# A change to a kernel

A Trainium2 kernel in raw Bass for eight cores. Each change is traced through the code before it is run; then its result is given, and at the end why.

## The inputs

The reference program's inputs, by name, type and shape, before any split over the cores:

~~~text
x: float32 [8, 64, 256, 4]
x_txt: int32 [8, 77]
L0_tok_Wq_w: float32 [64, 64]
L0_tok_Wq_b: float32 [64]
L0_tok_Wk_w: float32 [64, 64]
L0_tok_Wk_b: float32 [64]
L0_tok_Wv_w: float32 [64, 64]
L0_tok_Wv_b: float32 [64]
L0_tok_w_bias: float32 [256, 256]
L0_tok_out_w: float32 [256, 256]
L0_tok_out_b: float32 [256]
L0_tok_ln_g: float32 [256]
L0_tok_ln_b: float32 [256]
L0_tok_local_mask: bool [256, 256]
L0_txt_emb_table: float32 [50257, 64]
L0_txt_conv_w: float32 [3, 64, 64]
L0_txt_conv_b: float32 [64]
L0_txt_spos0: float32 [64, 64]
L0_txt_spos1: float32 [64, 64]
L0_attn_q_proj_weight: float32 [256, 256]
L0_attn_k_proj_weight: float32 [256, 256]
L0_attn_v_proj_weight: float32 [256, 256]
L0_attn_o_proj_weight: float32 [256, 256]
L0_ffn_w_gate: int32 [768, 256]
L0_ffn_w_up: int32 [768, 256]
L0_ffn_w_down: int32 [256, 768]
~~~

## The kernel

This version passes the check below. Parts that the changes do not touch are left out, as marked.

~~~python
from contextlib import ExitStack
import numpy as np
import concourse.bass as bass
from concourse import mybir
CORES = 8
F, L, H4 = 64, 256, 4
MODEL = H4 * F
T = 77
S = L + T
HEADS, HD = 16, 16
HIDDEN = 768
P = 128
CH = MODEL // P
HC = HIDDEN // P
TILES = [(0, P), (P, P), (2 * P, T)]
QT = S // 3
QTE = QT + QT % 2
QW = [S, S - P, T]
QOFF = [0, S, 2 * S - P]
PW = sum(QW)
SB = -(-S // 32)
# ... lines 22 to 28 stand in the diff
BIG = 256.0
BY_TENSOR = (0, 1, 3, 5)
FIRST = {1: [("W", 0, 0), ("W", 0, 1), ("W", 1, 0), ("W", 1, 1)], 6: [("F", 2, 0)], 7: [("V", 1, 0)]}
BETWEEN = {1: [("Q", 3, 0)], 2: [("Q", 5, 0)],
           3: [("W", 2, 0)], 5: [("V", 0, 1), ("V", 0, 2)], 7: [("V", 1, 1), ("V", 1, 2)]}
AFTER = {1: [("K", 3, 0)], 2: [("K", 5, 0)], 3: [("W", 2, 1)], 4: [("V", 0, 0)]}
def _step(i):
    units = [("T", i - 2, 0)] if i >= 2 else []
    units += [("M", i, 1)] + FIRST.get(i, []) + [("X", i - 1, 0)]
    if i >= 2:
        units += [("T", i - 2, 1)]
# ... lines 40 to 46 left out
UNITS += [("T", 6, 0), ("X", 7, 0), ("T", 6, 1), ("V", 2, 0), ("T", 7, 0), ("V", 2, 1), ("T", 7, 1), ("V", 2, 2),
# ... lines 48 to 56 left out
def read_out(unit):
    kind, pr, f = unit
    return {"P": ("low_ready", 2 * pr + 2), "M": ("row_max", 2 * pr + f + 1),
            "T": ("exp_done", 3 * pr + 2 * f + 1)}[kind]
FFN_ORDER = (2, 0, 1)
def build(nc, x_mix, x_flat, tokens, pos, wkvq, wbt, maskt, outw, rows3,
          emb, convw, spos, wqkv_t, wo_t, select, shift_rows, wgu, wd, out):
    f32, bf16, f16 = mybir.dt.float32, mybir.dt.bfloat16, mybir.dt.float16
    i32, u8 = mybir.dt.int32, mybir.dt.uint8
    ALU, ACT, AX = mybir.AluOpType, mybir.ActivationFunctionType, mybir.AxisListType
    ctx = ExitStack()
    with ctx:
        def sb(name, shape, dt=f32):
            return ctx.enter_context(nc.sbuf_tensor(name, shape, dt))
        ident = sb("ident", [P, P])
# ... lines 72 to 77 left out
        resid = sb("resid", [P, 3, MODEL])
        tok_sb = sb("tok_sb", [T, 1], i32)
        pos_sb = sb("pos_sb", [T, F])
        emb_sb = sb("emb_sb", [T, F])
        conv_sb = sb("conv_sb", [F + 1, 3, F])
        spos_sb = sb("spos_sb", [P, F])
        xcT = sb("xcT", [F + 1, T + 2])
        selx = sb("selx", [T, 2, F])
        smx = sb("smx", [T, 2])
# ... lines 87 to 93 stand in the diff
        wb_sb = sb("wb_sb", [P, 2, L])
        mask_sb = sb("mask_sb", [P, 2, L], u8)
        wbm = sb("wbm", [P, 2, L])
        ew = sb("ew", [P, 2, L])
        outw_sb = sb("outw_sb", [P, CH, MODEL])
        rows_sb = sb("rows_sb", [P, 3, MODEL])
        ekv = sb("ekv", [P, 2, 2, MODEL])
        tq = sb("tq", [P, CH, L])
        sg = sb("sg", [P, CH, L])
        rden = sb("rden", [P, CH, L])
        gd = sb("gd", [P, CH, L])
        yT = sb("yT", [P, CH, L])
        hg = sb("hg", [P, 2, MODEL])
        st_m, mv_m, ve_m, rs_m = sb("st_m", [P, 2, 6]), sb("mv_m", [P, 2, 2]), sb("ve_m", [P, 2]), sb("rs_m", [P, 2])
        st_a, mv_a, ve_a, rs_a = sb("st_a", [P, 3, 6]), sb("mv_a", [P, 3, 2]), sb("ve_a", [P, 3]), sb("rs_a", [P, 3])
        st_f, mv_f, ve_f, rs_f = sb("st_f", [P, 3, 6]), sb("mv_f", [P, 3, 2]), sb("ve_f", [P, 3]), sb("rs_f", [P, 3])
        wqkv_sb = sb("wqkv_sb", [P, 3, CH, MODEL])
        wo_sb = sb("wo_sb", [P, 2, MODEL])
        sel_sb = sb("sel_sb", [P, 4, 4, P], f16)
        shift_sb = sb("shift_sb", [P, 1])
        xln = sb("xln", [P, 3, MODEL])
        xlnT = sb("xlnT", [P, CH, S])
        q_hi, q_lo, k_hi, k_lo = (sb(n, [P, CH, S], f16) for n in ("q_hi", "q_lo", "k_hi", "k_lo"))
# ... lines 117 to 125 left out
        scale = sb("scale", [P, SB * 32])
        oh = sb("oh", [P, GROUPS, S])
        xlnf = sb("xlnf", [P, 3, MODEL])
        xfh = sb("xfh", [P, CH, S], f16)
        xfl = sb("xfl", [P, CH, S], f16)
# ... lines 131 to 135 left out
        ost = sb("ost", [P, 3, MODEL])
        wgu_sb = sb("wgu_sb", [P, 2, CH, HIDDEN], f16)
        wd_sb = sb("wd_sb", [P, HC, MODEL], f16)
        ones = nc.const_aps.tensor(1.0, [P, 512], bf16)
        PAIRS = [ctx.enter_context(nc.psum_tensor(f"banks{i}", [P, 1024], f32)) for i in range(4)]
        bank = [PAIRS[i // 2][:, 512 * (i % 2):512 * (i % 2) + 512] for i in range(8)]
        VALUES = (bank[0][:, 0:MODEL], bank[1][:, 0:MODEL], bank[7][:, 0:MODEL])
        RES = (bank[2][:, 0:MODEL], bank[5][:, 0:MODEL], bank[6][:, 0:MODEL])
        def stack_bank(u):
            return {0: bank[2:4], 1: bank[4:6]}.get(u[1], (bank[7], bank[7]))["QK".index(u[0])]
# ... lines 146 to 161 stand in the diff
        mt_tr shifted st_mm exp_done selected pv_mm norm_steps normed joined oproj_mm resid_kept
        ffn_bn ffn_aggr ffn_eps ffn_rstd ffn_applied fxt_tr
        fx_hi fx_lo gate_mm up_mm tanh_done a_ready h_ready h_hi h_lo h_last h_hi_last h_lo_last
        down_mm final_ready out_stored""".split()
        names += [f"stacks_{pr}" for pr in range(HPAIRS) if pr not in BY_TENSOR]
        s = {n: ctx.enter_context(nc.semaphore(n)) for n in names}
        block = ctx.enter_context(nc.Block())
        @block.sync
# ... lines 170 to 186 stand in the diff
            sp.wait_ge(s["stack_consts"], 1)
            for pr in range(HPAIRS):
                if pr in BY_TENSOR:
                    continue
                c, row = pr // 4, 2 * HD * (pr % 4)
                for halved, parts in (("high_ready", ((QS, q_hi, (0, 1)), (KS, k_hi, (0, 2)))),
                                      ("low_ready", ((QS, q_lo, (2,)), (KS, k_lo, (1,))))):
                    for qk, (stack, src, slots) in enumerate(parts):
                        sp.wait_ge(s[halved], 2 * c + qk + 1)
                        for slot in slots:
                            sp.dma_start(stack[slot:P:4, pr, 0:S], src[row:row + 2 * HD, c, :]) \
                                .then_inc(s[f"stacks_{pr}"], 16)
            sp.wait_ge(s["final_ready"], 2)
            sp.dma_start(out[0:2 * P, :].rearrange("(t p) m -> p t m", t=2), ost[:, 0:2, :]) \
                .then_inc(s["out_stored"], 16)
            sp.wait_ge(s["final_ready"], 3)
            sp.dma_start(out[2 * P:S, :], ost[0:T, 2, :]).then_inc(s["out_stored"], 16)
            sp.wait_ge(s["out_stored"], 32)
# ... lines 205 to 211 stand in the diff
            g.memset(ident_h[:, :], 0.0).then_inc(s["consts_ready"], 1)
            pool.wait_ge(s["consts_ready"], 4)
            for m in (ident, identb, ident_h):
                g.affine_select(out=m[:, :], in_=m[:, :], compare_op=ALU.not_equal, fill=1.0, base=0,
                                pattern=[[-1, P]], channel_multiplier=1).then_inc(s["consts_ready"], 1)
            g.affine_select(out=causal[:, :], in_=causal[:, :], compare_op=ALU.is_ge, fill=MASKED, base=0,
                            pattern=[[-1, QT]], channel_multiplier=1).then_inc(s["consts_ready"], 1)
            pool.wait_ge(s["loaded_tok"], 16)
            g.indirect_dma_start(emb_sb[:, :], None, emb, bass.IndirectOffsetOnAxis(tok_sb[:, 0:1], 0)) \
                .then_inc(s["gathered"], 16)
            g.memset(nhalf[:, :], -0.5)
            g.memset(half[:, :], 0.5).then_inc(s["consts_ready"], 1)
            g.memset(V[:, :, :, :], 0.0).then_inc(s["zeros_ready"], 1)
            pool.wait_ge(s["zeros_ready"], 1)
# ... lines 226 to 252 stand in the diff
                    pool.wait_ge(s["mt_tr"], pr - 1)
                m = mx[0:QT, pr, :, :]
                hi, lo = (mhl[0:QT, pr % 2, :, :].rearrange("p t (e w) -> p t e w", e=2)[:, :, :, 3 + 4 * n]
                          for n in range(2))
                g.tensor_scalar(hi, m, -1.0 / BIG, None, ALU.mult).then_inc(s["maxima_ready"], 1)
                pool.wait_ge(s["maxima_ready"], 3 * pr + 1)
                g.tensor_scalar(mbig[0:QT, :, :], hi, BIG, None, ALU.mult).then_inc(s["maxima_ready"], 1)
                pool.wait_ge(s["maxima_ready"], 3 * pr + 2)
                g.tensor_tensor(lo, m, mbig[0:QT, :, :], ALU.add).then_inc(s["maxima_ready"], 1)
            for u in UNITS:
# ... lines 263 to 265 left out
                if kind != "T":
                    continue
                for kt in ((0,), (1, 2))[f]:
                    rows = TILES[kt][1]
                    pool.wait_ge(s["exp_done"], 3 * pr + kt + 1)
                    blk = probs[0:rows, pr, :, QOFF[kt]:QOFF[kt] + rows]
                    g.affine_select(out=blk, in_=blk, compare_op=ALU.is_ge, fill=0.0, base=0,
                                    pattern=[[0, 2], [1, rows]], channel_multiplier=-1).then_inc(s["selected"], 1)
            for n, t in enumerate(FFN_ORDER):
                inverse_root("ffn", t, n + 1, ve_f, rs_f)
            for c in range(HC - 1):
                pool.wait_ge(s["h_hi"], c + 1)
                g.tensor_tensor(hTl[:, c, :], hh[:, c % 2, :], hTh[:, c, :], ALU.subtract).then_inc(s["h_lo"], 1)
# ... lines 279 to 292 stand in the diff
            act.wait_ge(s["consts_ready"], 9)
# ... lines 294 to 315 stand in the diff
                a.copy(xlnT[:, :, t0:t0 + rows], XT[n][:, 0:CH * P].rearrange("p (c w) -> p c w", c=CH)[:, :, 0:rows]) \
                    .then_inc(s["xt_copied"], 1)
            def high_halves(pr):
                for qk, dst in enumerate((q_hi, k_hi)):
                    act.wait_ge(s["qk_mm"], 2 * pr + qk + 1)
                    a.copy(dst[:, pr, :], PAIRS[(0, 3)[pr]][:, 512 * qk:512 * qk + S]).then_inc(s["high_ready"], 1)
            def query_stack(pr, src):
                act.wait_ge(s["stack_mm"], 2 * BY_TENSOR.index(pr) + 1)
                a.copy(QS[:, pr, 0:S], src[:, 0:S]).then_inc(s["stacked"], 1)
            def key_stack(pr, src):
                act.wait_ge(s["stack_mm"], 2 * BY_TENSOR.index(pr) + 2)
                a.activation(KS[:, pr, 0:S], src[:, 0:S], ACT.Identity, bias=shift_sb[:, 0:1]).then_inc(s["stacked"], 1)
            def value_copies(t):
                act.wait_ge(s["v_mm"], t + 1)
                rows = TILES[t][1]
                for b in range(2):
                    last = a.copy(V[0:rows, t, :, :].rearrange("p (c b j) w -> p c b j w", b=2, j=4)
# ... lines 333 to 337 left out
            for u in UNITS:
# ... lines 339 to 347 left out
                elif kind == "T":
                    pair = PAIRS[place(u)]
                    act.wait_ge(s["st_mm"], 2 * pr + f + 1)
                    for kt in ((0,), (1, 2))[f]:
                        rows, off = TILES[kt][1], (0, 0, QW[1])[kt]
                        a.activation(probs[0:rows, pr, :, QOFF[kt]:QOFF[kt] + QW[kt]],
                                     pair[0:rows, :].rearrange("p (e w) -> p e w", e=2)[:, :, off:off + QW[kt]],
                                     ACT.Exp, scale=HD ** -0.5).then_inc(s["exp_done"], 1)
            for n, t in enumerate(FFN_ORDER):
                t0, rows = TILES[t]
                act.wait_ge(s["fxt_tr"], n + 1)
                a.copy(xfh[:, :, t0:t0 + rows], XFT[n][:, 0:CH * P].rearrange("p (c w) -> p c w", c=CH)[:, :, 0:rows]) \
                    .then_inc(s["fx_hi"], 1)
            act.wait_ge(s["ffn_applied"], len(TILES))
            for t, (_, rows) in enumerate(TILES):
                a.copy(resid[0:rows, t, :], RES[t][0:rows, :]).then_inc(s["resid_kept"], 1)
            for c in range(HC + 1):
                if c < HC:
# ... lines 366 to 368 left out
                    a.activation(tg[:, c % 2, :], GATE_UP[c % 2][0][:, 0:S], ACT.Tanh, scale=0.5 / 127.0) \
                        .then_inc(s["tanh_done"], 1)
                if 0 < c < HC:
                    act.wait_ge(s["h_ready"], c)
                    a.copy(hTh[:, c - 1, :], hh[:, (c - 1) % 2, :]).then_inc(s["h_hi"], 1)
            for n, r in enumerate(LAST):
                act.wait_ge(s["h_last"], n + 1)
                a.copy(hTh[:, HC - 1, r], hh[:, (HC - 1) % 2, r]).then_inc(s["h_hi_last"], 1)
# ... lines 377 to 389 stand in the diff
                v.tensor_tensor(ekv[:, t, 0, :].rearrange("p (h d) -> p h d", h=H4),
                                ekv[:, t, 1, :].rearrange("p (h d) -> p h d", h=H4),
# ... lines 392 to 428 stand in the diff
                def sums(self, t, src):
                    rows = TILES[t][1]
                    v.bn_stats(self.st[0:rows, t, :], src).then_inc(s[self.name + "_bn"], 1)
                def moments(self, t, count):
                    rows = TILES[t][1]
                    dve.wait_ge(s[self.name + "_bn"], count)
                    v.bn_aggr(self.mv[0:rows, t, :], self.st[0:rows, t, :]).then_inc(s[self.name + "_aggr"], 1)
                def add_eps(self, t, tiles):
                    rows = TILES[t][1]
                    dve.wait_ge(s[self.name + "_aggr"], tiles)
                    v.tensor_scalar(self.ve[0:rows, t:t + 1], self.mv[0:rows, t, 1:2], EPS, None, ALU.add) \
                        .then_inc(s[self.name + "_eps"], 1)
                def apply(self, t, count, src, dst):
                    rows = TILES[t][1]
                    dve.wait_ge(s[self.name + "_rstd"], count)
                    v.tensor_scalar(dst[0:rows, t, :], src, self.mv[0:rows, t, 0:1], self.rs[0:rows, t:t + 1],
                                    ALU.subtract, ALU.mult).then_inc(s[self.name + "_applied"], 1)
            mix = Norm("mix", st_m, mv_m, ve_m, rs_m)
            att = Norm("att", st_a, mv_a, ve_a, rs_a)
            ffn = Norm("ffn", st_f, mv_f, ve_f, rs_f)
            def mixed(t):
                return bank[1 + t][:, 0:MODEL]
            def gain(t):
                dve.wait_ge(s["mix_aggr"], t + 1)
                v.scalar_tensor_tensor(out=hg[:, t, :], in0=mixed(t), scalar=mv_m[:, t, 0:1], in1=rows_sb[:, 1, :],
                                       op0=ALU.subtract, op1=ALU.mult).then_inc(s["mix_gain"], 1)
            def shift(t):
                dve.wait_ge(s["mix_rstd"], t + 1)
                dve.wait_ge(s["mix_gain"], t + 1)
                v.scalar_tensor_tensor(out=resid[:, t, :], in0=hg[:, t, :], scalar=rs_m[:, t:t + 1],
# ... lines 459 to 490 stand in the diff
            t0, rows = TILES[2]
            dve.wait_ge(s["xt_tr"], 3)
            v.tensor_copy(xlnT[:, :, t0:t0 + rows],
                          XT[2][:, 0:CH * P].rearrange("p (c w) -> p c w", c=CH)[:, :, 0:rows]) \
                .then_inc(s["xt_copied_last"], 1)
            def low_halves(c):
                pair = PAIRS[(0, 3)[c]]
                for qk, (hi, lo) in enumerate(((q_hi, q_lo), (k_hi, k_lo))):
                    dve.wait_ge(s["high_ready"], 2 * c + qk + 1)
                    v.tensor_tensor(lo[:, c, :], pair[:, 512 * qk:512 * qk + S], hi[:, c, :], ALU.subtract) \
                        .then_inc(s["low_ready"], 1)
            def row_max(u, pair):
# ... lines 503 to 505 left out
                for t, off in (((0, 0), (1, QT)), ((2, 0),))[f]:
                    last = v.tensor_reduce(mx[0:QT, pr, t, :], both[:, :, off:off + QT * (t + 1)], axis=AX.X,
                                           op=ALU.max)
                last.then_inc(s["row_max"], 1)
            def shift_queries(pr):
                dve.wait_ge(s["mt_tr"], pr + 1)
                q3 = QS[:, pr, 0:S].rearrange("p (t w) -> p t w", t=3)
                v.tensor_tensor(q3, q3, MAXIMA.rearrange("p (t w) -> p t w", t=3)[:, :, 0:QT], ALU.add) \
# ... lines 514 to 517 left out
            def invert_sums(g):
                dve.wait_ge(s["norm_steps"], 3 * g + 1)
                v.reciprocal(denr[:, g % 2, :, g % 2],
                             denT[:, :].rearrange("p (b c) -> p b c", c=32)[:, :, HD * (1 - g % 2)]) \
                    .then_inc(s["norm_steps"], 1)
            def spread_inverses(g):
                dve.wait_ge(s["norm_steps"], 3 * g + 2)
                v.transpose(scale[:, :], denr[:, g % 2, :, :].unsqueeze(3).to_broadcast([P, SB, 2, HD])) \
                    .then_inc(s["norm_steps"], 1)
            def normalise(g):
                dve.wait_ge(s["norm_steps"], 3 * g + 3)
                for r in (slice(0, S),) if g < GROUPS - 1 else LAST_HEADS:
                    v.tensor_tensor(oh[:, g, r], scale[:, r], WV[g][:, r], ALU.mult).then_inc(s["normed"], 1)
            def join(g, r, count):
                dve.wait_ge(s["normed"], count)
                v.tensor_tensor(oh[:, g, r], oh[:, g, r], oh[:, g + 1, r], ALU.add).then_inc(s["joined"], 1)
            low_halves(0)
            dve.wait_ge(s["stack_mm"], 1)
            v.tensor_copy(QS[:, 0, 0:S], bank[2][:, 0:S]).then_inc(s["first_queries"], 1)
            for u in UNITS:
# ... lines 538 to 554 left out
                elif u == ("X", HPAIRS - 1, 0):
# ... lines 556 to 559 left out
                    join(0, slice(0, S), 2)
# ... lines 561 to 565 left out
            for n, r in enumerate(LAST_HEADS):
# ... lines 567 to 569 left out
            def ffn_sums(t, parts):
                dve.wait_ge(s["oproj_mm"], parts)
                ffn.sums(t, attended(t))
            def low_half(n):
                t0, rows = TILES[FFN_ORDER[n]]
                dve.wait_ge(s["fx_hi"], n + 1)
                v.tensor_tensor(xfl[:, :, t0:t0 + rows],
                                XFT[n][:, 0:CH * P].rearrange("p (c w) -> p c w", c=CH)[:, :, 0:rows],
                                xfh[:, :, t0:t0 + rows], ALU.subtract).then_inc(s["fx_lo"], 1)
            ffn_sums(2, 1)
            ffn.moments(2, 1)
            ffn_sums(0, 2)
            ffn.add_eps(2, 1)
            ffn.moments(0, 2)
            ffn_sums(1, 3)
            ffn.add_eps(0, 2)
            ffn.moments(1, 3)
            ffn.add_eps(1, 3)
            ffn.apply(2, 1, attended(2), xlnf)
            ffn.apply(0, 2, attended(0), xlnf)
            ffn.apply(1, 3, attended(1), xlnf)
# ... lines 591 to 593 left out
            for c in range(HC):
                gate, up = GATE_UP[c % 2]
                dve.wait_ge(s["tanh_done"], c + 1)
                v.scalar_tensor_tensor(out=ag[:, c % 2, :], in0=tg[:, c % 2, :], scalar=1.0, in1=gate[:, 0:S],
                                       op0=ALU.add, op1=ALU.mult).then_inc(s["a_ready"], 1)
# ... lines 599 to 602 left out
                for n, r in enumerate((slice(0, S),) if c < HC - 1 else LAST):
                    v.scalar_tensor_tensor(out=hh[:, c % 2, r], in0=ag[:, c % 2, r], scalar=HSCALE / (2 * 127.0 ** 2),
                                           in1=up[:, r], op0=ALU.mult, op1=ALU.mult) \
                        .then_inc(s["h_ready" if c < HC - 1 else "h_last"], 1)
            for n, r in enumerate(LAST):
                dve.wait_ge(s["h_hi_last"], n + 1)
                v.tensor_tensor(hTl[:, HC - 1, r], hh[:, (HC - 1) % 2, r], hTh[:, HC - 1, r], ALU.subtract) \
                    .then_inc(s["h_lo_last"], 1)
            for t, (_, rows) in enumerate(TILES):
                dve.wait_ge(s["down_mm"], t + 1)
                v.scalar_tensor_tensor(out=ost[0:rows, t, :], in0=DOWN[t][0:rows, 0:MODEL],
                                       scalar=1.0 / (127.0 * HSCALE), in1=resid[0:rows, t, :],
                                       op0=ALU.mult, op1=ALU.add).then_inc(s["final_ready"], 1)
        @block.tensor
        def _(pe):
            mm, tr = nc.tensor.matmul, nc.tensor.transpose
# ... lines 619 to 677 stand in the diff
            keep_warm(bank[4], WARM_NORM[0])
            def project(dst, qk, c, t0, cols):
                for kc in range(CH):
                    last = mm(dst[:, t0:t0 + cols], wqkv_sb[:, qk, kc, P * c:P * c + P], xlnT[:, kc, t0:t0 + cols],
                              start=(kc == 0), stop=(kc == CH - 1))
                return last
            def values(t, kc):
                t0, rows = TILES[t]
                dst = VALUES[t]
                last = mm(dst[0:rows, :], xlnT[:, kc, t0:t0 + rows], wqkv_sb[:, 2, kc, :], start=(kc == 0),
                          stop=(kc == CH - 1), skip_group_check=True)
                if kc == CH - 1:
                    last.then_inc(s["v_mm"], 1)
            pe.wait_ge(s["loaded_qkv"], 16)
            def columns(n):
                pe.wait_ge(s["att_applied"], n + 1)
                rows = TILES[n][1]
                for c in range(CH):
                    last = tr(XT[n][:, P * c:P * c + rows], xln[0:rows, n, P * c:P * c + P], ident[0:rows, 0:rows])
# ... lines 697 to 706 left out
            keep_warm(bank[5], WARM_NORM[1])
# ... lines 708 to 719 left out
            def stack(pr, qk, dst):
# ... lines 721 to 723 left out
                mm(dst[:, 0:S], sel_sb[:, pr % 4, 2 * qk, :], hi[:, c, :], start=True, stop=False)
                pe.wait_ge(s["low_ready"], 2 * c + qk + 1)
                mm(dst[:, 0:S], sel_sb[:, pr % 4, 2 * qk + 1, :], lo[:, c, :], start=False, stop=True) \
                    .then_inc(s["stack_mm"], 1)
            def scores_by_query(u, pair):
# ... lines 729 to 735 left out
                for n, (t, off) in enumerate((((0, 0), (1, QT)), ((2, 0),))[f]):
                    for e in range(2):
                        dst, r = pair[0:QT, 512 * e:512 * e + 512], slice(STK * e, STK * e + STK)
                        mm(dst[:, off:off + QT * (t + 1)], QS[r, pr, QT * t:QT * t + QT], KS[r, pr, 0:QT * (t + 1)],
                           start=(n == 0), stop=False, skip_group_check=True)
                for e in range(2):
                    dst = pair[0:QT, 512 * e:512 * e + S]
                    if f == 0:
                        at = dst.rearrange("p (b w) -> p b w", b=3)[:, 0:3:2, :]
                        mask = causal[0:QT, :].unsqueeze(1).to_broadcast([QT, 2, QT])
                    else:
                        at, mask = dst[:, 2 * QT:S], causal[0:QT, :]
                    last = mm(at, identb[0:QT, 0:QT], mask, start=False, stop=True, skip_group_check=True)
                last.then_inc(s["row_max_mm"], 1)
            def maxima_to_rows(u):
# ... lines 751 to 756 left out
                for t in range(3):
                    last = tr(MAXIMA[:, QTE * t:QTE * t + QT], mhl[0:QT, pr % 2, t, :],
                              ident_h[0:QT, 0:QT])
                last.then_inc(s["mt_tr"], 1)
            def scores_by_key(u, pair):
                _, pr, f = u
                pe.wait_ge(s["shifted"], pr + 1)
                for n, kt in enumerate(((0,), (1, 2))[f]):
                    t0, rows = TILES[kt]
                    for e in range(2):
                        r = slice(STK * e, STK * e + STK)
                        off = 512 * e + (0, 0, QW[1])[kt]
                        last = mm(pair[0:rows, off:off + QW[kt]], KS[r, pr, t0:t0 + rows], QS[r, pr, t0:S],
                                  start=(n == 0), stop=True, skip_group_check=True)
                last.then_inc(s["st_mm"], 1)
            def weighted_values(u):
                _, g, kt = u
                t0, rows = TILES[kt]
                pe.wait_ge(s["selected"], 3 * (2 * g + 1) + kt + 1)
                for j in range(4):
                    last = mm(WV[g][32 * j:32 * j + 32, t0:S], V[0:rows, kt, 4 * g + j, :],
                              probs[0:rows, 2 * g + j // 2, j % 2, QOFF[kt]:QOFF[kt] + QW[kt]],
                              start=(kt == 0), stop=(kt == len(TILES) - 1), skip_group_check=True)
                if kt == len(TILES) - 1:
                    last.then_inc(s["pv_mm"], 1)
            def residual_tokens(f):
                for t in ((0, 1), (2,))[f]:
                    rows = TILES[t][1]
                    mm(RES[t][0:rows, :], ident[0:rows, 0:rows], resid[0:rows, t, :], start=True, stop=False,
                       skip_group_check=True)
            def out_projection(g, f):
                pe.wait_ge(s["joined"], 3 - f if g else 1)
                for t in ((0, 1), (2,))[f]:
                    t0, rows = TILES[t]
                    last = mm(RES[t][0:rows, :], oh[:, g, t0:t0 + rows], wo_sb[:, g // 2, :], start=False,
# ... lines 792 to 797 left out
            for u in UNITS:
# ... lines 799 to 817 left out
                elif kind == "X":
                    maxima_to_rows(u)
                elif kind == "T":
# ... lines 821 to 835 left out
                elif kind == "F":
                    keep_warm(bank[6], pr)
# ... lines 838 to 846 left out
            keep_warm(bank[0], WARM_FFN)
            def ffn_columns(n):
# ... lines 849 to 851 left out
                for c in range(CH):
                    last = tr(XFT[n][:, P * c:P * c + rows], xlnf[0:rows, t, P * c:P * c + P], ident[0:rows, 0:rows])
                last.then_inc(s["fxt_tr"], 1)
            def first_chunk(n, x, halved):
                t0, rows = TILES[FFN_ORDER[n]]
                pe.wait_ge(s[halved], n + 1)
                for gu, done in enumerate(("gate_mm", "up_mm")):
                    for kc in range(CH):
                        last = mm(GATE_UP[0][gu][:, t0:t0 + rows], wgu_sb[:, gu, kc, 0:P], x[:, kc, t0:t0 + rows],
                                  start=(kc == 0 and x is xfh), stop=(kc == CH - 1 and x is xfl), skip_group_check=True)
# ... lines 862 to 864 left out
            keep_warm(bank[0], 1)
            ffn_columns(1)
            pe.wait_ge(s["loaded_ffw"], 32)
# ... lines 868 to 873 left out
            def ffn_product(dst, gu, c, name):
                for kc in range(CH):
                    for x in (xfh, xfl):
                        last = mm(dst[:, 0:S], wgu_sb[:, gu, kc, P * c:P * c + P], x[:, kc, :],
                                  start=(kc == 0 and x is xfh), stop=(kc == CH - 1 and x is xfl))
                last.then_inc(s[name], 1)
            for c in range(1, HC + 3):
# ... lines 881 to 889 left out
                if c >= 3:
                    k = c - 3
                    def down(x, t):
                        t0, rows = TILES[t]
                        return mm(DOWN[t][0:rows, 0:MODEL], x[:, k, t0:t0 + rows], wd_sb[:, k, :],
# ... lines 895 to 907 left out
def kernel(**inputs):
# ... lines 909 to 912 left out
    def halves(w):
        return w.T.reshape(-1, P, w.shape[0]).transpose(1, 0, 2)
    select = np.zeros((4, 2, HD, 4, 4, 2, HD, 4), np.float16)
    pairs, dims = np.arange(4)[:, None], np.arange(HD)[None, :]
    for which, slots in enumerate(((0, 1), (2,), (0, 2), (1,))):
# ... lines 918 to 920 left out
    shift_rows = np.zeros((2, HD, 4, 1), np.float32)
    shift_rows[:, 0, 3] = BIG
    shift_rows[:, 1, 3] = -1.0
    depth = F // 2
    angle = np.arange(T, dtype=np.float32)[:, None] * \
        (np.float32(1.0) / np.float32(2500) ** (np.arange(depth, dtype=np.float32)[None, :] / np.float32(depth)))
    pos = np.concatenate([np.sin(angle), np.cos(angle)], -1).astype(np.float32)
    conv = np.concatenate([x["L0_txt_conv_w"].transpose(1, 0, 2), np.zeros((1, 3, F), np.float32)], 0)
    conv[F, 2, :] = x["L0_txt_conv_b"]
    wo = x["L0_attn_o_proj_weight"].T.reshape(2, 2, 4, HD, MODEL).transpose(2, 1, 3, 0, 4)
    wkvq = np.concatenate([np.concatenate([x[f"L0_tok_W{n}_w"].T, x[f"L0_tok_W{n}_b"][None]], 0) for n in "kvq"], 1)
    shared = dict(
        pos=pos, wkvq=wkvq,
        wbt=halves(x["L0_tok_w_bias"]), maskt=halves(x["L0_tok_local_mask"]),
        outw=x["L0_tok_out_w"].reshape(CH, P, MODEL).transpose(1, 0, 2),
        rows3=np.broadcast_to(np.stack([x["L0_tok_out_b"], x["L0_tok_ln_g"], x["L0_tok_ln_b"]])[None],
                              (P, 3, MODEL)),
        emb=x["L0_txt_emb_table"], convw=conv,
        spos=np.concatenate([x["L0_txt_spos0"], x["L0_txt_spos1"]], 0),
        wqkv_t=np.stack([halves(x[f"L0_attn_{n}_proj_weight"]) for n in "qkv"], 1),
        wo_t=wo.reshape(P, 2, MODEL),
        select=select.reshape(P, 4, 4, P), shift_rows=shift_rows.reshape(P, 1),
        wgu=np.stack([halves(x["L0_ffn_w_gate"]), halves(x["L0_ffn_w_up"])], 1),
        wd=halves(x["L0_ffn_w_down"]),
# ... lines 945 to 951 stand in the diff
    nc = bacc.Bacc("TRN2", target_bir_lowering=False, num_devices=1)
    shared = {n: np.ascontiguousarray(a) for n, a in shared.items()}
    sent = [{f"in_{n}": a for n, a in shared.items()} for _ in range(CORES)]
    for core in range(CORES):
        sent[core].update({f"in_{n}": np.ascontiguousarray(a[core]) for n, a in own.items()})
    args = {}
# ... lines 958 to 960 left out
    args["out"] = nc.dram_tensor("out", (S, MODEL), mb.dt.float32, kind="ExternalOutput").ap()
    build(nc, **args)
    r = run_bass_kernel_spmd(nc, sent, core_ids=list(range(CORES)))
    return np.stack([r.results[core]["out"] for core in range(CORES)])
~~~

## The check

Each version is built for the chip and then run in the instruction-level simulator with its race detector on. The run must end, and the outputs must be finite and agree with the reference within bounds. A version can fail by a data race, a semaphore race, a deadlock, NaN or inf, wrong values, a read of memory that it has not written, or a refusal by the build. The simulator fills memory that was never written with NaN and refuses most reads of bytes that still belong to an earlier tile.

## Change 1, to the kernel above

~~~diff
--- before.py
+++ after.py
@@ -22,7 +22,7 @@
 EPS = 1e-5
 MASKED = -1e30
 HSCALE = 0.5
-WARM, WARM_NORM, WARM_FFN = 6, (10, 2), 7
+WARM, WARM_NORM, WARM_FFN = (3, 3, 2), (6, 2), 7
 HPAIRS = HEADS // 2
 STK = 64
 GROUPS = HEADS // 4
@@ -87,7 +87,7 @@
         ssum = sb("ssum", [T, 2])
         srec = sb("srec", [T, 2])
         selT = sb("selT", [P, T])
-        xs = sb("xs", [F + 1, H4, L])
+        xs = sb("xs", [F + 1, 2, H4, P])
         xf = sb("xf", [P, 2, MODEL])
         xfb = sb("xfb", [P, 2, MODEL])
         wkvq_sb = sb("wkvq_sb", [F + 1, 3 * F])
@@ -146,16 +146,17 @@
         WV = (bank[7], bank[7], bank[3], bank[4])
         MAXIMA = bank[6][:, 0:3 * QTE // 2].bitcast(f16)
         XFT = (bank[7], bank[4], bank[3])
+        DEN = ((bank[3], bank[7]), (bank[4], bank[6]))
         LAST = (slice(0, P), slice(P, S))
         LAST_HEADS = (slice(2 * P, S), slice(0, 2 * P))
         GATE_UP = (bank[0:2], bank[4:6])
         DOWN = (bank[2], bank[3], bank[6])
         XT = bank[3:6]
-        names = """loaded_tok loaded_x loaded_wkvq loaded_wb xfb_ready loaded_text loaded_xf loaded_rows
+        names = """loaded_tok loaded_x loaded_x_rest loaded_wkvq loaded_wb loaded_mask xfb_ready loaded_text loaded_xf loaded_rows
         loaded_outw loaded_qkv loaded_sel loaded_shift loaded_wo loaded_ffw consts_ready zeros_ready gathered
         dve_consts mix_consts ew_ready
-        kv_mm q_mm ek_ready ekv_ready tq_ready sg_ready den_mm num_mm den_inverse gate_by_den gate_last y_ready mixout_mm
-        mix_bn mix_aggr mix_eps mix_gain mix_rstd resid_ready text_step text_tr text_mm text_act
+        kv_mm q_mm ek_ready ekv_ready tq_ready sg_ready den_mm num_mm den_inverse gate_by_den y_ready mixout_mm
+        mix_bn mix_aggr mix_eps mix_gain mix_rstd resid_ready text_step text_shifted text_tr text_mm text_act
         att_bn att_aggr att_eps att_rstd att_applied
         xt_tr xt_copied xt_copied_last qk_mm high_ready low_ready stack_consts stack_mm first_queries stacked
         v_mm v_ready row_max_mm row_max maxima_ready
@@ -170,17 +171,16 @@
         def _(sp):
             def load(dst, src, name):
                 sp.dma_start(dst, src).then_inc(s[name], 16)
-            load(xs[0:F, :, :], x_mix, "loaded_x")
-            load(wkvq_sb[:, :], wkvq, "loaded_wkvq")
+            load(xs[0:F, 0, :, :], x_mix[:, 0, :, :], "loaded_x")
+            load(xs[0:F, 1, :, :], x_mix[:, 1, :, :], "loaded_x_rest")
             load(wb_sb[:, :, :], wbt, "loaded_wb")
-            load(mask_sb[:, :, :], maskt, "loaded_wb")
             load(xf[:, :, :], x_flat, "loaded_xf")
             load(rows_sb[:, :, :], rows3, "loaded_rows")
-            load(shift_sb[:, :], shift_rows, "loaded_shift")
             load(pos_sb[:, :], pos, "loaded_text")
             load(conv_sb[:, :, :], convw, "loaded_text")
+            load(shift_sb[:, :], shift_rows, "loaded_shift")
+            load(outw_sb[:, :, :], outw, "loaded_outw")
             load(spos_sb[:, :], spos, "loaded_text")
-            load(outw_sb[:, :, :], outw, "loaded_outw")
             load(wqkv_sb[:, :, :, :], wqkv_t, "loaded_qkv")
             load(sel_sb[:, :, :, :], select, "loaded_sel")
             load(wo_sb[:, :, :], wo_t, "loaded_wo")
@@ -205,7 +205,6 @@
         @block.gpsimd
         def _(pool):
             g = nc.gpsimd
-            pool.dma_start(tok_sb[:, :], tokens).then_inc(s["loaded_tok"], 16)
             g.memset(ident[:, :], 0.0).then_inc(s["consts_ready"], 1)
             g.memset(identb[:, :], 0.0).then_inc(s["consts_ready"], 1)
             g.memset(causal[:, :], 0.0).then_inc(s["consts_ready"], 1)
@@ -226,27 +225,35 @@
             for b in range(2):
                 g.memset(V.rearrange("p t (c b j) w -> p t c b j w", b=2, j=4)[:, :, :, b, :, HD * (1 - b)], 1.0) \
                     .then_inc(s["zeros_ready"], 1)
-            pool.wait_ge(s["loaded_xf"], 16)
-            pool.wait_ge(s["loaded_rows"], 16)
-            g.tensor_tensor(xfb[:, :, :], xf[:, :, :], rows_sb[:, 0:1, :].to_broadcast([P, 2, MODEL]), ALU.add) \
-                .then_inc(s["xfb_ready"], 1)
-            pool.wait_ge(s["sg_ready"], 1)
-            for n in range(3):
-                t, c = n // CH, n % CH
-                pool.wait_ge(s["den_inverse"], n + 1)
+            def biased_input(t):
+                pool.wait_ge(s["loaded_xf"], 16)
+                pool.wait_ge(s["loaded_rows"], 16)
+                g.tensor_tensor(xfb[:, t, :], xf[:, t, :], rows_sb[:, 0, :], ALU.add).then_inc(s["xfb_ready"], 1)
+            def gate(t, c):
+                pool.wait_ge(s["den_inverse"], CH * t + c + 1)
                 r = slice(P * t, P * t + P)
                 g.tensor_tensor(gd[:, c, r], rden[:, c, r], sg[:, c, r], ALU.mult).then_inc(s["gate_by_den"], 1)
-            pool.dma_start(wgu_sb[:, :, :, :], wgu).then_inc(s["loaded_ffw"], 16)
-            pool.dma_start(wd_sb[:, :, :], wd).then_inc(s["loaded_ffw"], 16)
             def inverse_root(name, t, count, ve, rs):
                 rows = TILES[t][1]
                 pool.wait_ge(s[name + "_eps"], count)
                 g.tensor_tensor(rs[0:rows, t:t + 1], ve[0:rows, t:t + 1], nhalf[0:rows, 0:1], ALU.pow) \
                     .then_inc(s[name + "_rstd"], 1)
-            for t in range(2):
-                inverse_root("mix", t, t + 1, ve_m, rs_m)
+            pool.wait_ge(s["sg_ready"], 1)
+            gate(0, 0)
+            gate(0, 1)
+            biased_input(0)
+            gate(1, 0)
+            gate(1, 1)
+            biased_input(1)
+            inverse_root("mix", 0, 1, ve_m, rs_m)
+            pool.wait_ge(s["text_step"], 2)
+            g.tensor_tensor(selx[:, :, :], resid[0:T, 2, :].rearrange("p (k w f) -> p k w f", k=2, w=2)[:, :, 0, :],
+                            smx[:, :].unsqueeze(2).to_broadcast([T, 2, F]), ALU.subtract).then_inc(s["text_shifted"], 1)
+            inverse_root("mix", 1, 2, ve_m, rs_m)
             for t in range(3):
                 inverse_root("att", t, t + 1, ve_a, rs_a)
+            pool.dma_start(wgu_sb[:, :, :, :], wgu).then_inc(s["loaded_ffw"], 16)
+            pool.dma_start(wd_sb[:, :, :], wd).then_inc(s["loaded_ffw"], 16)
             def split_max(pr):
                 pool.wait_ge(s["row_max"], 2 * pr + 2)
                 if pr >= 2:
@@ -279,14 +286,17 @@
         @block.scalar
         def _(act):
             a = nc.scalar
+            act.dma_start(wkvq_sb[:, :], wkvq).then_inc(s["loaded_wkvq"], 16)
+            act.dma_start(mask_sb[:, :, :], maskt).then_inc(s["loaded_mask"], 16)
+            act.dma_start(tok_sb[:, :], tokens).then_inc(s["loaded_tok"], 16)
             a.activation(wake[0:1, :], ones[0:1, 0:1], ACT.Exp).then_inc(s["ew_ready"], 1)
-            act.wait_ge(s["mix_consts"], 1)
-            a.activation(ew[:, :, :], wbm[:, :, :], ACT.Exp).then_inc(s["ew_ready"], 1)
             for t in range(2):
                 act.wait_ge(s["kv_mm"], t + 1)
                 a.activation(ekv[:, t, 1, :].rearrange("p (h d) -> p h d", h=H4),
                              bank[t].rearrange("p (h w d) -> p h w d", h=H4, w=2)[:, :, 0, :], ACT.Exp) \
                     .then_inc(s["ek_ready"], 1)
+            act.wait_ge(s["mix_consts"], 1)
+            a.activation(ew[:, :, :], wbm[:, :, :], ACT.Exp).then_inc(s["ew_ready"], 1)
             act.wait_ge(s["q_mm"], 1)
             a.activation(tq[:, :, :], bank[2].rearrange("p (c l) -> p c l", c=CH), ACT.Tanh, scale=0.5) \
                 .then_inc(s["tq_ready"], 1)
@@ -294,22 +304,24 @@
             act.wait_ge(s["tq_ready"], 1)
             a.activation(sg[:, :, :], tq[:, :, :], ACT.Identity, bias=half[:, 0:1], scale=0.5) \
                 .then_inc(s["sg_ready"], 1)
-            act.wait_ge(s["text_tr"], 1)
-            act.wait_ge(s["dve_consts"], 2)
-            a.copy(xcT[0:F, 2:T + 2], bank[6][0:F, 0:T]).then_inc(s["text_act"], 1)
             act.wait_ge(s["loaded_shift"], 16)
             act.wait_ge(s["dve_consts"], 4)
             a.activation(KS[:, 1:HPAIRS, :], QS[:, 1:HPAIRS, :], ACT.Identity, bias=shift_sb[:, 0:1]) \
                 .then_inc(s["stack_consts"], 1)
-            act.wait_ge(s["text_step"], 4)
+            act.wait_ge(s["text_tr"], 1)
+            act.wait_ge(s["dve_consts"], 2)
+            a.copy(xcT[0:F, 2:T + 2], bank[3][0:F, 0:T]).then_inc(s["text_act"], 1)
+            text = resid[0:T, 2, :].rearrange("p (k w f) -> p k w f", k=2, w=2)
+            act.wait_ge(s["text_mm"], 1)
+            a.copy(text[:, 1, 0, :], bank[7][0:T, 0:F]).then_inc(s["text_act"], 1)
+            act.wait_ge(s["text_shifted"], 1)
             a.activation(selx[:, :, :], selx[:, :, :], ACT.Exp).then_inc(s["text_act"], 1)
             act.wait_ge(s["text_tr"], 2)
             a.copy(selT[:, :], bank[6][:, P:P + T]).then_inc(s["text_act"], 1)
-            act.wait_ge(s["text_step"], 6)
+            act.wait_ge(s["text_step"], 4)
             act.wait_ge(s["text_mm"], 2)
             for k, src in enumerate((bank[7][0:T, F:2 * F], bank[6][0:T, L:L + F])):
-                a.activation(resid[0:T, 2, :].rearrange("p (k w f) -> p k w f", k=2, w=2)[:, k, 1, :], src, ACT.Copy,
-                             scale=srec[:, k:k + 1]).then_inc(s["text_act"], 1)
+                a.activation(text[:, k, 1, :], src, ACT.Copy, scale=srec[:, k:k + 1]).then_inc(s["text_act"], 1)
             for n in range(2):
                 t0, rows = TILES[n]
                 act.wait_ge(s["xt_tr"], n + 1)
@@ -377,13 +389,14 @@
         @block.vector
         def _(dve):
             v = nc.vector
-            v.memset(xs[F:F + 1, :, :], 1.0).then_inc(s["dve_consts"], 1)
+            v.memset(xs[F:F + 1, :, :, :], 1.0).then_inc(s["dve_consts"], 1)
             v.memset(xcT[0:F, 0:2], 0.0)
             v.memset(xcT[F:F + 1, :], 1.0).then_inc(s["dve_consts"], 1)
             v.memset(mhl[:, :, :, :], 0.0).then_inc(s["dve_consts"], 1)
             v.memset(QS[:, 1:HPAIRS, :], 0.0).then_inc(s["dve_consts"], 1)
             v.memset(denr[:, :, :, :], 0.0).then_inc(s["dve_consts"], 1)
-            dve.wait_ge(s["loaded_wb"], 32)
+            dve.wait_ge(s["loaded_wb"], 16)
+            dve.wait_ge(s["loaded_mask"], 16)
             v.tensor_tensor(wbm[:, :, :], wb_sb[:, :, :], mask_sb[:, :, :], ALU.mult).then_inc(s["mix_consts"], 1)
             for t in range(2):
                 dve.wait_ge(s["ek_ready"], t + 1)
@@ -392,37 +405,25 @@
                                 bank[t].rearrange("p (h w d) -> p h w d", h=H4, w=2)[:, :, 1, :],
                                 ALU.mult).then_inc(s["ekv_ready"], 1)
             xe_x1 = resid[0:T, 2, :].rearrange("p (k w f) -> p k w f", k=2, w=2)
+            def average(t):
+                r = slice(P * t, P * t + P)
+                dve.wait_ge(s["num_mm"], t + 1)
+                dve.wait_ge(s["gate_by_den"], CH * t + CH)
+                v.tensor_tensor(yT[:, :, r], gd[:, :, r],
+                                bank[(5, 0)[t]][:, 0:MODEL].rearrange("p (c l) -> p c l", c=CH), ALU.mult).then_inc(s["y_ready"], 1)
+            def invert(t, c):
+                dve.wait_ge(s["den_mm"], CH * t + c + 1)
+                v.reciprocal(rden[:, c, P * t:P * t + P], DEN[t][c][:, 0:P]) \
+                    .then_inc(s["den_inverse"], 1)
+            invert(0, 0)
+            invert(0, 1)
+            invert(1, 0)
             dve.wait_ge(s["loaded_text"], 48)
             dve.wait_ge(s["gathered"], 16)
             v.scalar_tensor_tensor(out=xe_x1[:, 0, 0, :], in0=emb_sb[:, :], scalar=float(F) ** 0.5, in1=pos_sb[:, :],
                                    op0=ALU.mult, op1=ALU.add).then_inc(s["text_step"], 1)
-            def average(t):
-                r = slice(P * t, P * t + P)
-                dve.wait_ge(s["num_mm"], t + 1)
-                dve.wait_ge(s["gate_by_den"], t + 2)
-                v.tensor_tensor(yT[:, :, r], gd[:, :, r],
-                                bank[(5, 0)[t]][:, 0:MODEL].rearrange("p (c l) -> p c l", c=CH), ALU.mult).then_inc(s["y_ready"], 1)
-            def invert(t, c):
-                v.reciprocal(rden[:, c, P * t:P * t + P], bank[3 + t][:, P * c:P * c + P]) \
-                    .then_inc(s["den_inverse"], 1)
-            dve.wait_ge(s["den_mm"], 1)
-            invert(0, 0)
-            invert(0, 1)
-            dve.wait_ge(s["den_mm"], 2)
-            invert(1, 0)
             average(0)
-            dve.wait_ge(s["text_mm"], 1)
-            v.tensor_copy(xe_x1[:, 1, 0, :], bank[7][0:T, 0:F]).then_inc(s["text_step"], 1)
             invert(1, 1)
-            dve.wait_ge(s["text_step"], 2)
-            v.tensor_reduce(smx[:, :], xe_x1[:, :, 0, :], axis=AX.X, op=ALU.max).then_inc(s["text_step"], 1)
-            dve.wait_ge(s["den_inverse"], 4)
-            v.tensor_tensor(gd[:, 1, P:L], rden[:, 1, P:L], sg[:, 1, P:L], ALU.mult).then_inc(s["gate_last"], 1)
-            dve.wait_ge(s["text_step"], 3)
-            v.tensor_tensor(selx[:, :, :], xe_x1[:, :, 0, :], smx[:, :].unsqueeze(2).to_broadcast([T, 2, F]),
-                            ALU.subtract).then_inc(s["text_step"], 1)
-            dve.wait_ge(s["gate_last"], 1)
-            average(1)
             class Norm:
                 def __init__(self, name, st, mv, ve, rs):
                     self.name, self.st, self.mv, self.ve, self.rs = name, st, mv, ve, rs
@@ -459,32 +460,35 @@
                                        in1=rows_sb[:, 2, :], op0=ALU.mult, op1=ALU.add).then_inc(s["resid_ready"], 1)
             dve.wait_ge(s["mixout_mm"], 1)
             mix.sums(0, mixed(0))
-            dve.wait_ge(s["text_act"], 2)
-            v.tensor_reduce(ssum[:, :], selx[:, :, :], axis=AX.X, op=ALU.add).then_inc(s["text_step"], 1)
             mix.moments(0, 1)
             mix.add_eps(0, 1)
-            dve.wait_ge(s["text_step"], 5)
-            v.reciprocal(srec[:, :], ssum[:, :]).then_inc(s["text_step"], 1)
+            average(1)
             gain(0)
+            dve.wait_ge(s["text_act"], 2)
+            v.tensor_reduce(smx[:, :], xe_x1[:, :, 0, :], axis=AX.X, op=ALU.max).then_inc(s["text_step"], 1)
+            shift(0)
             dve.wait_ge(s["mixout_mm"], 2)
             mix.sums(1, mixed(1))
-            mix.moments(1, 2)
-            shift(0)
-            mix.add_eps(1, 2)
             dve.wait_ge(s["resid_ready"], 1)
             att.sums(0, resid[:, 0, :])
+            mix.moments(1, 2)
+            att.moments(0, 1)
+            mix.add_eps(1, 2)
+            att.add_eps(0, 1)
             gain(1)
-            att.moments(0, 1)
+            dve.wait_ge(s["text_act"], 3)
+            v.tensor_reduce(ssum[:, :], selx[:, :, :], axis=AX.X, op=ALU.add).then_inc(s["text_step"], 1)
             shift(1)
-            att.add_eps(0, 1)
-            dve.wait_ge(s["text_act"], 5)
-            att.sums(2, resid[0:T, 2, :])
+            dve.wait_ge(s["text_step"], 3)
+            v.reciprocal(srec[:, :], ssum[:, :]).then_inc(s["text_step"], 1)
+            att.apply(0, 1, resid[:, 0, :], xln)
             dve.wait_ge(s["resid_ready"], 2)
             att.sums(1, resid[:, 1, :])
-            att.apply(0, 1, resid[:, 0, :], xln)
-            att.moments(2, 2)
-            att.moments(1, 3)
-            att.add_eps(1, 3)
+            att.moments(1, 2)
+            att.add_eps(1, 2)
+            dve.wait_ge(s["text_act"], 6)
+            att.sums(2, resid[0:T, 2, :])
+            att.moments(2, 3)
             att.add_eps(2, 3)
             att.apply(1, 2, resid[:, 1, :], xln)
             att.apply(2, 3, resid[0:T, 2, :], xln)
@@ -619,59 +623,61 @@
             def keep_warm(dst, n):
                 for _ in range(n):
                     mm(dst, ones[:, 0:P], ones, start=True, stop=True)
-            for b in (7, 3, 4):
-                keep_warm(bank[b], WARM // 3)
+            for b, n in zip((7, 3, 4), WARM):
+                keep_warm(bank[b], n)
             pe.wait_ge(s["dve_consts"], 1)
-            pe.wait_ge(s["loaded_x"], 16)
             pe.wait_ge(s["loaded_wkvq"], 16)
-            for t in range(2):
+            for t, name in enumerate(("loaded_x", "loaded_x_rest")):
+                pe.wait_ge(s[name], 16)
                 for h in range(H4):
-                    last = mm(bank[t][:, P * h:P * h + P], xs[:, h, P * t:P * t + P], wkvq_sb[:, 0:2 * F],
+                    last = mm(bank[t][:, P * h:P * h + P], xs[:, t, h, :], wkvq_sb[:, 0:2 * F],
                               start=True, stop=True)
                 last.then_inc(s["kv_mm"], 1)
             for h in range(H4):
-                last = mm(bank[2][F * (h % 2):F * (h % 2) + F, L * (h // 2):L * (h // 2) + L],
-                          wkvq_sb[:, 2 * F:3 * F], xs[:, h, :], start=True, stop=True)
+                last = mm(bank[2][F * (h % 2):F * (h % 2) + F, L * (h // 2):L * (h // 2) + L].rearrange("p (t l) -> p t l", t=2),
+                          wkvq_sb[:, 2 * F:3 * F], xs[:, :, h, :], start=True, stop=True)
             last.then_inc(s["q_mm"], 1)
-            def averages(dst, nd, t, name):
+            def average(dst, nd, t, c):
+                for kt in range(2):
+                    last = mm(dst, ekv[:, kt, nd, P * c:P * c + P], ew[:, kt, P * t:P * t + P],
+                              start=(kt == 0), stop=(kt == 1))
+                return last
+            def denominators(t):
                 for c in range(CH):
-                    for kt in range(2):
-                        last = mm(dst[:, P * c:P * c + P], ekv[:, kt, nd, P * c:P * c + P], ew[:, kt, P * t:P * t + P],
-                                  start=(kt == 0), stop=(kt == 1))
-                last.then_inc(s[name], 1)
+                    average(DEN[t][c][:, 0:P], 1, t, c).then_inc(s["den_mm"], 1)
+            def numerators(t):
+                for c in range(CH):
+                    last = average(bank[(5, 0)[t]][:, P * c:P * c + P], 0, t, c)
+                last.then_inc(s["num_mm"], 1)
             pe.wait_ge(s["ew_ready"], 2)
             pe.wait_ge(s["ek_ready"], 2)
-            averages(bank[3], 1, 0, "den_mm")
-            averages(bank[4], 1, 1, "den_mm")
+            denominators(0)
+            pe.wait_ge(s["ekv_ready"], 2)
+            numerators(0)
+            denominators(1)
+            numerators(1)
             pe.wait_ge(s["consts_ready"], 8)
             pe.wait_ge(s["text_step"], 1)
-            tr(bank[6][0:F, 0:T], resid[0:T, 2, 0:F], ident[0:T, 0:T]).then_inc(s["text_tr"], 1)
-            pe.wait_ge(s["ekv_ready"], 2)
-            averages(bank[5], 0, 0, "num_mm")
+            tr(bank[3][0:F, 0:T], resid[0:T, 2, 0:F], ident[0:T, 0:T]).then_inc(s["text_tr"], 1)
+            def mixer_out(t):
+                pe.wait_ge(s["y_ready"], t + 1)
+                for c in range(CH):
+                    mm(bank[1 + t][:, 0:MODEL], yT[:, c, P * t:P * t + P], outw_sb[:, c, :], start=(c == 0), stop=False)
+                pe.wait_ge(s["xfb_ready"], t + 1)
+                mm(bank[1 + t][:, 0:MODEL], ident[:, :], xfb[:, t, :], start=False, stop=True) \
+                    .then_inc(s["mixout_mm"], 1)
+            pe.wait_ge(s["loaded_outw"], 16)
+            mixer_out(0)
             pe.wait_ge(s["text_act"], 1)
             for tap in range(3):
                 last = mm(bank[7][0:T, 0:F], xcT[:, tap:tap + T], conv_sb[:, tap, :], start=(tap == 0), stop=(tap == 2))
             last.then_inc(s["text_mm"], 1)
-            def residual(t):
-                mm(bank[1 + t][:, 0:MODEL], ident[:, :], xfb[:, t, :], start=True, stop=False)
-            def mixer_out(t):
-                pe.wait_ge(s["y_ready"], t + 1)
-                for c in range(CH):
-                    last = mm(bank[1 + t][:, 0:MODEL], yT[:, c, P * t:P * t + P], outw_sb[:, c, :],
-                              start=False, stop=(c == 1))
-                last.then_inc(s["mixout_mm"], 1)
-            pe.wait_ge(s["xfb_ready"], 1)
-            residual(0)
-            averages(bank[0], 0, 1, "num_mm")
-            pe.wait_ge(s["loaded_outw"], 16)
-            mixer_out(0)
             pe.wait_ge(s["tq_ready"], 1)
-            residual(1)
             mixer_out(1)
-            pe.wait_ge(s["text_act"], 2)
+            pe.wait_ge(s["text_act"], 3)
             tr(bank[6][:, P:P + T], selx[:, :, :].rearrange("p k f -> p (k f)"), ident[0:T, 0:T]) \
                 .then_inc(s["text_tr"], 1)
-            pe.wait_ge(s["text_act"], 3)
+            pe.wait_ge(s["text_act"], 4)
             for k, dst in enumerate((bank[7][0:T, F:2 * F], bank[6][0:T, L:L + F])):
                 last = mm(dst, selT[F * k:F * k + F, :], spos_sb[F * k:F * k + F, :], start=True, stop=True)
             last.then_inc(s["text_mm"], 1)
@@ -945,7 +951,7 @@
     )
     xm = x["x"]
     own = dict(
-        x_mix=xm.transpose(0, 1, 3, 2),
+        x_mix=xm.reshape(CORES, F, 2, P, H4).transpose(0, 1, 2, 4, 3),
         x_flat=xm.transpose(0, 2, 3, 1).reshape(CORES, 2, P, MODEL).transpose(0, 2, 1, 3),
         tokens=x["x_txt"].reshape(CORES, T, 1),
     )
~~~

### Trace

1. The diff, hunk by hunk.
 - Constants: WARM becomes (3, 3, 2), WARM_NORM (6, 2).
 - `xs` is reshaped to [65, 2, 4, 128]; 1024 floats per partition, as before.
 - DEN = ((bank3, bank7), (bank4, bank6)). Semaphores added: loaded_x_rest, loaded_mask, text_shifted; gate_last goes.
 - Sync: x in two loads, mask and wkvq leave, shift and outw move.
 - Pool: the tok load leaves; biased_input, gate, the selx subtraction and the wgu/wd loads are rearranged.
 - Scalar: three loads added, ew after the ekv exponentials, text copies moved.
 - Vector: invert per chunk, average(1) later, text steps renumbered.
 - Tensor: denominators and numerators per t, text transpose into bank 3, residual added last in mixer_out.
 - Host: x_mix is reshaped to (8, 64, 2, 4, 128).

2. Host layout. The old x_mix was xm.transpose(0,1,3,2), so xm is [core, F, L, H4]. Reshape (F, 2, P, H4), transposed (0,1,2,4,3), gives [F, t, h, l]. `load(xs[0:F, 0, :, :], x_mix[:, 0, :, :])` matches. In q_mm the output `bank[2][..., L*(h//2) : +L]` split (t l) has 2×128 and the moving `xs[:, :, h, :]` has 2×128 with step 512: l order is right. It is 256 columns, one bank.

3. Ones row: `v.memset(xs[F:F+1,...])` increments dve_consts to 1; PE waits 1. The x loads write partitions 0–63 only. loaded_wkvq has one load, 16, waited. Both x loads have their own semaphore. loaded_wb 16 and loaded_mask 16 are each one load. loaded_text takes pos, conv, spos: 48, waited in full by DVE before the text step. Conv matmuls on PE follow text_act ≥ 1, which follows text_tr, which follows text_step 1, which follows 48. Closed, spos included.

4. Scalar queue start: `wake` Exp raises ew_ready to 1, ew to 2. The ekv exponentials wait kv_mm t+1, and kv_mm needs no ew. PE `ew_ready` ≥ 2 waits for mix_consts, which DVE gives before its ek_ready waits. No cycle. On DVE, mix_consts follows mask and wb loads; Act's ekv does not depend on it.

5. Denominators. PE: denominators(0) writes bank 3 and bank 7; keep_warm wrote those earlier on the same engine, in order. den_mm rises 1, 2. ekv_ready 2, then numerators(0) into bank 5. denominators(1) into bank 4, bank 6: den_mm 3, 4. numerators(1) into bank 0. Does ekv exp or multiplication still read bank 0? ekv_ready 2 covers DVE's reads of banks 0 and 1, and ek_ready 2 covers Act's. Closed. Bank 6 has no earlier user.

6. DVE `invert(t,c)` waits den_mm 2t+c+1 and reads its own bank: (0,0) bank 3 at 1, (0,1) bank 7 at 2, (1,0) bank 4 at 3, (1,1) bank 6 at 4. PE meanwhile writes other banks: during (0,0) PE writes bank 7, then 5. No same-bank pair. den_inverse in order: 1..4; gate(t,c) waits 2t+c+1, matching (0,0),(0,1),(1,0),(1,1). sg_ready 1 is waited first.

7. Text transpose: `tr(bank[3][0:F, 0:T], ...)` while DVE could read bank 3 in invert(0,0)? PE waits `text_step` ≥ 1, which DVE raises after invert(0,0), (0,1) and (1,0) in its queue. A DVE instruction's completion ahead of a later one's is plausible for a FIFO, each raising its own semaphore on completion; the two also share one queue, so the reading is done before. Act copies bank 3 after text_tr 1: PE's next bank 3 write is XT[0] in columns(0), after att_applied 1. Does that imply the Act copy is over? Conv waits text_act 1 on PE earlier. Closed.

8. Conv into bank 7 after text_act 1. invert(0,1) read bank 7 before text_step 1; closed as above. Act copies bank 7 to text[:,1,0] (text_act 2) at text_mm 1. PE writes bank 7 again, columns F:2F, at text_act ≥ 4, after that copy. Bank 6: selx transpose at text_act ≥ 3, while invert(1,1) reads bank 6? invert(1,1) follows average(0) on DVE. text_act 3 is the Exp, after text_shifted, after Pool's wait of text_step 2, the smx reduce, which comes after invert(1,1) on DVE. Closed.

9. mixer_out(0): bank 1 written start at kc 0. Waits y_ready 1. Readers of bank 1: ekv reads, closed by ekv_ready 2. `xfb_ready` ≥ 1 then the identity matmul, stop=True; ident was made at consts_ready, PE waited 8 (3 more than 5 others: 4 memsets + 4 selects = 8). mixer_out(1) in bank 2: the tanh read bank 2, PE waits tq_ready 1. Concurrent readers: mixed(0) in bank 1 only. loaded_outw waited.

10. Deadlock question. PE: text_step 1 wait needs DVE invert(1,0), needs den_mm 3, already issued; also loaded_text and gathered. `gathered` needs Pool: loaded_tok from Act's queue, consts 4. Pool's indirect DMA sits before everything else. Act's tok load is at its head. mixer_out(0) needs average(0): num_mm 1 and gate_by_den 2; Pool's gate(0,0), (0,1) need sg_ready; Act's sg needs half (consts_ready 9), set by Pool before sg. biased_input(0) waits the loads; gate(1,0) needs den_inverse 3. gate(1,1) needs invert(1,1) after average(0), which needs gate_by_den 2 only. No cycle.

11. DVE next: mixout_mm 1 sums, moments, add_eps, then average(1): num_mm 2, gate_by_den 4. PE is then at text_act 1 and conv; Act reaches text_act 1 after loaded_shift and dve_consts 4. mixer_out(1) needs y_ready 2: given. xfb_ready 2 follows gate(1,1). gain(0) waits mix_aggr 1. Then `text_act` ≥ 2 for smx: Act needs text_mm 1, PE gave it before mixer_out(1). shift(0) waits mix_rstd 1, Pool after xfb(1). Pool then waits text_step 2, given before shift(0). inverse_root mix 1 needs mix_eps 2, DVE add_eps(1,2) after mixout_mm 2. Closes; shift(0) never waits on text_shifted.

12. selx on Pool reads text[:, :, 0] and smx. xe written by DVE text_step 1, x1 by Act text_act 2. Pool waits text_step 2 only. DVE waited text_act 2 before the reduce that raises text_step to 2, so the order is transitive. smx is raised to Pool by the same step. ssum on DVE waits text_act 3, the Exp; reciprocal waits text_step 3; Act waits text_step 4. Counts: 1 xe, 2 smx, 3 ssum, 4 srec. Right.

13. text_act counts: 1 copy xcT, 2 x1, 3 Exp, 4 selT, 5 and 6 final scalings. DVE's att.sums(2) waits 6; PE waits 1, 3, 4. PE's two selT products write banks 7 (F:2F) and 6 (L:L+F, 256..320) after selT's read, text_act 4. Readers after text_mm 2: Act. Does DVE need waits before att.sums(2)? Exp reads and writes selx in place after text_shifted; ssum reads selx while PE transposes it: two reads.

14. Norm counts. mix: bn 1, 2; moments(0,1), (1,2). att: sums 0, 1, 2; moments(0,1), (1,2), (2,3); add_eps the same; Pool's att loop t = 0, 1, 2 with counts 1, 2, 3, matching eps order. apply(0,1), (1,2), (2,3); the tensor waits att_applied n+1 for columns(n). add_eps(1,2) for mix after moments(1,2), waits aggr 2. gain(1) needs aggr 2, shift(1) rstd 2. att.apply(0,1) needs Pool's att root 0, after mix root 1 and selx; Pool needs mix_eps 2 and att_eps 1, both before. att.sums(1) waits resid_ready 2. `resid` tile 0 rows vs tile 2: disjoint slots.

15. XT banks 3–5 in columns: bank 4 last read by invert(1,0), bank 5 by average(0), both on DVE before att.apply. Pool's wgu/wd DMA moved later, loaded_ffw still 32 in total, waited `>= 32`. keep_warm(bank[4], 6) at the end of the mixer: bank 4's reader invert(1,0) was before text_step 1, which PE waited. keep_warm(bank[5], WARM_NORM[1]): bank 5 read by average(0), y_ready 1 waited; placement against XT is unchanged in count, its neighbours are left out. Value copies and later VALUES banks 0 and 1: mixed(0) in bank 1 is read by gain(0), before att_applied. bank 0: average(1), y_ready 2. Bank 2: gain(1) before att_applied 2.

16. Legality. Pool operands are SBUF only: xfb, xf, rows, gd, rden, sg, selx, resid, smx. Pool's selx reads and writes partitions 0–76. Pool-to-Pool dependencies: nhalf written by an earlier memset, ahead of the V memset whose zeros_ready 1 Pool then waits for. Act DMA from its queue is allowed. V is untouched. mask as u8 on the Act queue needs no cast. x DMA source has 512-byte runs; fine. PE K=65 operands at base 0 as before.

17. Weighing. The riskiest new access is the transpose into bank 3 and the conv into bank 7 over the reciprocals' inputs. `pe.wait_ge(s["text_step"], 1)` orders them only through DVE program order: rden's reads finish before the later instruction's increment. The Trainium skill calls VectorE's queue strict FIFO, which fits. For bank 6 the chain also runs through Pool's gate(1,1), which waited den_inverse 4. Bank 3 and 7 also have gate(0,1) behind average(0)'s wait, though not ahead of the transpose. No other count or cycle is open, so the forecast is a pass, with a race report as the remaining risk.

Verdict before the run: it passes the check (chance of passing: 80 in 100).

### Result

The version passed the check. It also gave the right result on a Trainium2 chip.

## Why change 1 passed

A near version failed with a data race:

~~~text
PsumBankConflict: PSUM bank conflict (core 0): DVE READ(banks1) and the earlier PE WRITE(banks1) both use PSUM bank 3, partitions 0-31, and nothing orders them: the earlier instruction is PE instruction #24 and engine DVE is only synchronized with PE instructions through #22.
Prior Instruction I-733 :  PE Matmult out=[dt.float32@banks1_set+640:[[1024, 128], [1, 128]]] in=[dt.float32@ew_set+256:[[512, 128], [1, 128]], dt.float32@ekv_set+896:[[1024, 128], [1, 128]]] start_tensor_calc=False stop_tensor_calc=True tile_size=(128, 128) tile_position=(0, 0)  update:S[den_mm]++1
[cut]
~~~

From that version to this one (the hunks that bear on the fault; 2 others are left out):

~~~diff
--- before.py
+++ after.py
@@ -147,4 +147,5 @@
         MAXIMA = bank[6][:, 0:3 * QTE // 2].bitcast(f16)
         XFT = (bank[7], bank[4], bank[3])
+        DEN = ((bank[3], bank[7]), (bank[4], bank[6]))
         LAST = (slice(0, P), slice(P, S))
         LAST_HEADS = (slice(2 * P, S), slice(0, 2 * P))
@@ -413,5 +414,5 @@
             def invert(t, c):
                 dve.wait_ge(s["den_mm"], CH * t + c + 1)
-                v.reciprocal(rden[:, c, P * t:P * t + P], bank[3 + t][:, P * c:P * c + P]) \
+                v.reciprocal(rden[:, c, P * t:P * t + P], DEN[t][c][:, 0:P]) \
                     .then_inc(s["den_inverse"], 1)
             invert(0, 0)
@@ -639,13 +640,13 @@
             def average(dst, nd, t, c):
                 for kt in range(2):
-                    last = mm(dst[:, P * c:P * c + P], ekv[:, kt, nd, P * c:P * c + P], ew[:, kt, P * t:P * t + P],
+                    last = mm(dst, ekv[:, kt, nd, P * c:P * c + P], ew[:, kt, P * t:P * t + P],
                               start=(kt == 0), stop=(kt == 1))
                 return last
             def denominators(t):
                 for c in range(CH):
-                    average(bank[3 + t], 1, t, c).then_inc(s["den_mm"], 1)
+                    average(DEN[t][c][:, 0:P], 1, t, c).then_inc(s["den_mm"], 1)
             def numerators(t):
                 for c in range(CH):
-                    last = average(bank[(5, 0)[t]], 0, t, c)
+                    last = average(bank[(5, 0)[t]][:, P * c:P * c + P], 0, t, c)
                 last.then_inc(s["num_mm"], 1)
             pe.wait_ge(s["ew_ready"], 2)
~~~

`den_mm` now rises after each 128-column chunk, not once per token tile, so `invert(0, 0)` may read as soon as chunk 0 is finished, while the tensor engine goes straight on to chunk 1. In the near version both chunks of tile 0 lay in bank 3: the reciprocal read `bank[3 + t][:, P * c:P * c + P]` and chunk 1 was written to other columns of that bank. The message names this pair. I-733 writes `banks1_set+640`, which is 512 + 128, the second chunk of bank 3. Its `ekv_set+896` is 512 + 256 + 128, so kt 1, nd 1, c 1. The vector engine was ordered through instruction #22, and this write is #24.

The columns are disjoint, but the rule goes by bank and 32-partition quadrant: both the message and the Trainium skill's PSUM page state it, and the page says any two different engines there at once collide.

`DEN = ((bank[3], bank[7]), (bank[4], bank[6]))` gives each chunk a bank of its own, and writer and reader both index it as `DEN[t][c][:, 0:P]`. While bank 3 is read, the following matmuls write banks 7, 5, 4, 6 and 0. The earlier passing kernel shared a bank safely because its `den_mm` rose only after both chunks. What the near version does on a chip is not shown here.

The trace in hindsight. The forecast was right. Step 6 decided it: four chunks, four banks, and "No same-bank pair". It did not spell out that the per-chunk `den_mm`, with nothing that orders the read of chunk 0 and the write of chunk 1, makes separate banks necessary.

Two steps hold false words. Step 10: "Pool's indirect DMA sits before everything else"; four memsets and four `affine_select` instructions precede it. Step 16: "512-byte runs"; `x_mix[:, 0, :, :]` has 4 × 128 × 4 = 2,048 contiguous bytes per partition.

Steps 7 and 17 rested the bank 3 reuse on vector-queue order; the pass shows the detector accepts that order, and the one chip run gave the right result. Step 15 partly rested on left-out lines.

To carry over. When a semaphore that rose once per group of matmuls is made to rise per piece, check that the next piece does not write the same PSUM bank and quadrant that another engine is now free to read, even at different columns.
